# A change to a kernel

A Trainium2 kernel in raw Bass. Each change is traced through the code before it is run; then its result is given, and at the end why.

## The inputs

From the reference program:

~~~python
kernel_name = 'mk_decoder_preln_d1_seqx_r8_f648f7'
~~~

The reference program's inputs, by name, type and shape:

~~~text
x: float32 [16, 56, 128]
ctx_1024: float32 [16, 1500, 128]
mask_1x1xSxS2_if1: int32 [1, 1, 56, 1500]
L0_attn_in_proj_w: float32 [642, 128]
L0_attn_conv_w: float32 [384, 1, 4]
L0_attn_conv_b: float32 [384]
L0_attn_dt_bias: float32 [2]
L0_attn_A_log: float32 [2]
L0_attn_D_param: float32 [2]
L0_attn_norm_w: float32 [256]
L0_attn_out_proj_w: float32 [128, 256]
L0_xattn_wq: float32 [128, 128]
L0_xattn_bq: float32 [128]
L0_xattn_wk: float32 [128, 128]
L0_xattn_bk: float32 [128]
L0_xattn_wv: float32 [128, 128]
L0_xattn_bv: float32 [128]
L0_xattn_wo: float32 [128, 128]
L0_xattn_bo: float32 [128]
L0_ffn_ln1_w: float32 [128]
L0_ffn_ln2_w: float32 [128]
L0_ffn_wq: float32 [128, 128]
L0_ffn_wk: float32 [128, 128]
L0_ffn_wv: float32 [128, 128]
L0_ffn_wo: float32 [128, 128]
L0_ffn_gate_w: float32 [8, 128]
L0_ffn_w1: float32 [8, 256, 128]
L0_ffn_w2: float32 [8, 128, 256]
L0_ffn_w3: float32 [8, 256, 128]
~~~

## The kernel

This version passes the check below. Parts that the changes do not touch are left out, as marked.

~~~python
from contextlib import ExitStack
import concourse.bass as bass
from concourse import mybir
ALU = mybir.AluOpType
ACT = mybir.ActivationFunctionType
AX = mybir.AxisListType.X
F32 = mybir.dt.float32
F32R = mybir.dt.float32r
I32 = mybir.dt.int32
U32 = mybir.dt.uint32
U8 = mybir.dt.uint8
D = 128
B, S = 16, 56
TOK = B * S
PT = 2 * S
NP = B // 2
HALF = TOK // 2
CTX = 1500
CK = 125
NC = CTX // CK
KB = 500
NKB = CTX // KB
H, DK = 16, 8
GH = 4
NG = H // GH
GR = GH * DK
GQ = GH * S
STK = 3 * GR + 1
HQ = H * S
NT = HQ // 128
NU = NT * NKB
VH = DK + 1
VC = VH * (H + 2)
PVC = 5 * S
EPS = 1e-5
MASKED = -1e-9
DI, DS, HD = 256, 64, 128
MH = DI // HD
CONV = DI + 2 * DS
TAPS = 4
NE, FI = 8, 256
NF = FI // 128
SCALE = float(DK) ** -0.5
VGROUPS = [(t, VH * 3 * t, 3 * S * t, 3, 0) for t in range(4)] + \
          [(t, VH * (12 + 2 * t), S * (12 + 2 * t), 2, 3 * S) for t in range(2)]
ROW_STEPS = (9, 11)
VALUE_PARTS = [(slice(0, 128), slice(0, 3 * S)), (slice(0, 64), slice(3 * S, PVC))]
def widths(**kw):
    at, n = {}, 0
    for name, k in kw.items():
        at[name] = (n, k)
        n += k
    return at, n
CST, CST_N = widths(ident=128, spread=128, block=PVC, heads=H, groups=GH, start=PT, half=128, expert=NE)
MW, MW_N = widths(w_in=2 * DI + 2 * DS + MH, w_out=2 * D, norm=2, conv_b=1)
XW, XW_N = widths(wk=D, wv=D, bk=1, wo=2 * D, bv=2, wq3=NG * 3 * GR, wq=D, bq3=NG, bq=1)
FW, FW_N = widths(wq=D, wk=D, wv=D, wo=2 * D, gate=NE, ln1=1, ln2=1, w1=NE * FI, w3=NE * FI, w2=NE * NF * D)
class Batch:
    def __init__(self, reg, k):
        self.reg, self.k, self.parity = reg, k, k % 2
    def plus(self, n):
        return Batch(self.reg, self.k + n)
    def count(self, per, more=0):
        c = self.k * per + more
        return c if self.reg is None else self.reg * (2 * per) + c
    def buffer_count(self, per):
        c = (self.k // 2 + 1) * per
        return c if self.reg is None else self.reg * per + c
    def within(self, last):
        return self.reg is not None or 0 <= self.k < last
def wait(eng, sem, value):
    if not isinstance(value, int) or value > 0:
        eng.wait_ge(sem, value)
def in_register(eng, value):
    return value if isinstance(value, int) else eng.to_reg(value)
def build(nc, x, ctx_t, mask_t, mask_rows, cst_d, mw_d, xw_d, fw_d, conv_w, small, rows, out):
    es, context, early, query, cross, late = (ExitStack() for _ in range(6))
    with es:
        def sb(name, shape, dt=F32, where=es):
            return where.enter_context(nc.sbuf_tensor(name, shape, dt))
        def pb(name, shape):
            return es.enter_context(nc.psum_tensor(name, shape, F32))
        def sem(name):
            return es.enter_context(nc.semaphore(name))
        st = [pb(f"st{i}", [128, 2, 512]) for i in range(2)]
        mx = [pb(f"mx{i}", [128, 512]) for i in range(2)]
# ... lines 87 to 121 left out
        d_ident = sb("d_ident", [PT, MH, PT], where=early)
        xn = sb("xn", [PT, NP, D], where=early)
        u_tap = [sb(f"u_tap{k}", [D, B, S], where=early) for k in range(TAPS)]
        b_t, c_t = sb("b_t", [DS, TOK], where=early), sb("c_t", [DS, TOK], where=early)
        z_s = sb("z_s", [D, MH, TOK], where=early)
        x_s = sb("x_s", [PT, NP, DI], where=early)
        diag = sb("diag", [PT, NP, MH, PT], where=early)
        decay = sb("decay", [PT, NP * MH, PT], where=early)
        m_t = sb("m_t", [PT, NP, MH, PT], where=early)
        yg = sb("yg", [D, MH, TOK], where=early)
        sq = z_s
        dt_v, dt_e, dt_d, dt_z, dt_w, dt_q, dt_s, d_a = (
            sb(f"dt{i}", [PT, NP, MH], where=early) for i in range(8))
        early.close()
        k_stack[1] = sb("k_stack1", [STK, NG, CTX], F32R, cross)
        v_sb[1] = sb("v1", [CK, NC, VC], where=cross)
        q_stack = [sb(f"q_stack{i}", [STK, HQ], F32R, cross) for i in range(2)]
        q_all = sb("q_all", [D, TOK], F32R, cross)
        q_blk = [sb(f"q_blk{i}", [D, HQ], F32R, cross) for i in range(2)]
        q_parts = sb("q_parts", [3 * GR, NG, TOK], F32R, cross)
        part_max, row_max = sb("part_max", [128, NT, NKB], where=cross), sb("row_max", [128, NT], where=cross)
        neg_max = sb("neg_max", [128, NT], F32R, cross)
        u_mask, u_col = sb("u_mask", [128, PVC], where=cross), sb("u_col", [128, 2, S], where=cross)
        inv = sb("inv", [128, 2, S], where=cross)
        xn2, u2 = sb("xn2", [PT, NP, D], where=query), sb("u2", [D, TOK], where=query)
        q_f = [sb(f"q_f{i}", [3 * GR, TOK], where=query) for i in range(2)]
        query.close()
        p_sb = [sb(f"p{i}", [CK, HQ], where=cross) for i in range(3)]
        kept_rows = sb("kept_rows", [128, NT, CTX], U8, cross)
        kept_scores, masked_prob = sb("kept_scores", [128, KB], where=cross), sb("masked_prob", [128, HQ], where=cross)
        cross.close()
        context.close()
        xn3, sq3, rn3 = (sb(f"ffn{i}", [PT, NP, D], where=late) for i in range(3))
        f_t, fq_t, fk_t, r2_t = (sb(f"ffn_t{i}", [D, TOK], where=late) for i in range(4))
        fv = sb("fv", [128, NP, 2, VC], where=late)
        fqb = [sb(f"fqb{i}", [D, HQ], where=late) for i in range(B)]
        f_max = sb("f_max", [128, NP, NT, 2], where=late)
        f_neg = sb("f_neg", [128, NP, NT, 2], F32R, late)
        f_row = [sb(f"f_row{i}", [2, HQ], F32R, late) for i in range(2)]
        fp = [sb(f"fp{i}", [128, HQ], where=late) for i in range(2)]
        fu, fc = sb("fu", [128, 2, PVC], where=late), sb("fc", [128, 2, 2, S], where=late)
        f_inv = sb("f_inv", [128, 2, 2, S], where=late)
        h_t = [sb(f"h_t{i}", [128, NF, TOK], where=late) for i in range(2)]
        silu_a = [sb(f"silu_a{i}", [128, HALF], where=late) for i in range(2)]
        logits, top = sb("logits", [PT, NP, NE], where=late), sb("top", [PT, NP, 8], where=late)
        top_i, top_f = sb("top_i", [PT, NP, 8], U32, late), sb("top_f", [PT, NP, 2], where=late)
        gap2, e2, den2, r_1, r_2 = (sb(f"gate{i}", [PT, NP], where=late) for i in range(5))
        g_1, g_2, gates = (sb(f"gates{i}", [PT, NP, NE], where=late) for i in range(3))
        acc = sb("acc", [PT, NP, D], where=late)
        late.close()
        ld_x, ld_c, ld_w, ld_m, ld_s, ld_f = (sem(n) for n in ("ld_x", "ld_c", "ld_w", "ld_m", "ld_s", "ld_f"))
        ctx_in = [sem(f"ctx_in{i}") for i in range(2)]
        stacked = [sem(f"stacked{i}") for i in range(2)]
        k_ps, k_hi_done, k_lo_done = sem("k_ps"), sem("k_hi_done"), sem("k_lo_done")
        v_ps, v_done = sem("v_ps"), sem("v_done")
        q_blk_done, q_stack_done = sem("q_blk_done"), sem("q_stack_done")
        mx_ps, mx_read = sem("mx_ps"), sem("mx_read")
        max_done, neg_done = sem("max_done"), sem("neg_done")
        row_ps, row_done = sem("row_ps"), sem("row_done")
        st_ps, exp_done, pv_done = sem("st_ps"), sem("exp_done"), sem("pv_done")
        masked_done, half_fold, fold_done = sem("masked_done"), sem("half_fold"), sem("fold_done")
        den_ps, inv_done, o_done = sem("den_ps"), sem("inv_done"), sem("o_done")
        sig = {n: sem(n) for n in """
            const v_const stats_done aggr rstd_done xn u_ps u_mid tap dt_ps dt_in dt_abs dt_exp dt_scaled
            da_exp diag z_ps z_done bc_ps bc_done xc_ps x_done g_ps decay_ps decay m_half m_done y_ps yg sq
            o_ps ss_ps w_conv w_outn a_exp d_ident x1 u2_ps u2 q_ps q_f q_hi q_lo qa_ps qa bq
            x2_ps bv ss_done rn f_ps f_t fq_ps fq fk fv_ps fv fqb_even fqb_odd fmx_ps f_max f_neg frow_ps frow
            fst_ps fexp fpv_ps fu ffold_half ffold fden_ps f_inv fo fo_ps h1 r2_ps r2 lg_ps gap gexp gates
            ab_ps silu hid w2_ps w2_read fv_const""".split()}
        ld_k, any_done, flag_ps, flag_done = sem("ld_k"), sem("any_done"), sem("flag_ps"), sem("flag_done")
        raw_in, kept_done, part_done = sem("raw_in"), sem("kept_done"), sem("part_done")
        raw_exp, neg_spread, masked_prob_done = sem("raw_exp"), sem("neg_spread"), sem("masked_prob_done")
        def steps(eng, name):
            s, n = sem(name), [0]
            def step(ins):
                ins.then_inc(s, 1)
                n[0] += 1
                eng.wait_ge(s, n[0])
            return step
        def col(t, j):
            return t[:, j:j + 1]
        def bc(ap, shape, *at):
            for i in at:
                ap = ap.unsqueeze(i)
            return ap.broadcast_to(shape)
        flat_tap = [t[:, :, :].rearrange("p b s -> p (b s)") for t in u_tap]
        halves = [slice(0, HALF), slice(HALF, TOK)]
        def split(ap):
            return ap.rearrange("p (h n) -> p h n", h=2)
        block = es.enter_context(nc.Block())
        def pipeline(eng, iteration):
            iteration(Batch(None, 0))
            with eng.Fori(0, 6) as r:
                iteration(Batch(r, 1))
                iteration(Batch(r, 2))
            for k in range(13, B + 1):
                iteration(Batch(None, k))
        def by_mask(eng, cross_attention):
            eng.wait_ge(flag_done, 1)
            with eng.If(eng.value_load(flag[0:1, 0:1]) > 0):
                cross_attention(True)
            with eng.Else():
                cross_attention(False)
        def keys_read(b):
            return b.plus(1).count(NKB) if b.within(B) else B * NKB
        def fo_view(j, a):
            return o_all[:, a, j * PT:(j + 1) * PT]
        def units_of_step(s):
            return range(3) if s == 0 else range(2 * s + 1, min(2 * s + 3, NU))
# ... lines 231 to 237 left out
            def load_ctx(b):
                wait(sp, v_ps, b.plus(-1).count(NKB))
                sp.dma_start(ctx_sb[b.parity][:, :], ctx_t[:, bass.ds(b.count(CTX), CTX)]).then_inc(ctx_in[b.parity], 16)
            def stack_keys(b):
                split_done, used = in_register(sp, b.plus(1).count(NKB)), in_register(sp, b.plus(-1).count(NC))
                wait(sp, k_lo_done, split_done)
                wait(sp, st_ps, used)
                p = b.parity
                for n, part in enumerate((k_hi, k_lo, k_hi)):
                    for q in range(NG):
                        sp.dma_start(k_stack[p][n * GR:(n + 1) * GR, q, :].bitcast(F32),
                                     part[p][q * GR:(q + 1) * GR, :].bitcast(F32)).then_inc(stacked[p], 16)
# ... lines 250 to 260 left out
            def iteration(i):
                if i.plus(3).within(B):
                    load_ctx(i.plus(3))
                if i.plus(2).within(B):
                    stack_keys(i.plus(2))
# ... lines 266 to 270 left out
        def _(pe):
            def mm(o, lhs, rhs, start=True, stop=True):
                return pe.matmul(o, lhs, rhs, start=start, stop=stop, skip_group_check=True)
            def key_product(b, n):
                if n == 0:
                    wait(pe, ctx_in[b.parity], b.buffer_count(16))
                    if b.reg is None and b.k == 1:
                        wait(pe, v_done, NKB)
                    elif b.reg is not None or b.k > 1:
                        wait(pe, row_done, b.plus(-1).count(2))
                else:
                    wait(pe, k_lo_done, b.count(NKB, n))
                mm(ms[:, 0:KB], wk_t, ctx_sb[b.parity][:, n * KB:(n + 1) * KB]).then_inc(k_ps, 1)
# ... lines 284 to 296 left out
            def max_product(b, u):
                t, k = divmod(u, NKB)
                if u == 0:
                    wait(pe, q_blk_done, b.plus(1).count(1))
                    wait(pe, k_hi_done, b.plus(1).count(NKB))
                wait(pe, mx_read, b.count(NU, u - 1))
                mm(mx[(NU * b.parity + u) % 2][:, 0:KB], q_blk[b.parity][:, t * 128:(t + 1) * 128],
                   k_hi[b.parity][:, k * KB:(k + 1) * KB]).then_inc(mx_ps, 1)
            def row_product(b, n):
                wait(pe, neg_done, b.count(2, n + 1))
                if n == 1:
                    wait(pe, row_done, b.count(2, 1))
                elif b.reg is None and b.k == 0:
                    wait(pe, k_lo_done, 2 * NKB)
                else:
                    wait(pe, v_done, b.plus(1).count(NKB))
                ts = range(4) if n == 0 else range(4, NT)
                for t in ts:
                    last = mm(ms[0:1, (t - ts[0]) * 128:(t - ts[0] + 1) * 128], col(neg_max, t), ident_r[:, :])
                last.then_inc(row_ps, 1)
            def score_product(b, s):
                p = b.parity
                if s == 0:
                    wait(pe, stacked[p], b.buffer_count(16 * 3 * NG))
                    wait(pe, q_stack_done, b.plus(1).count(1))
                    wait(pe, row_done, b.plus(1).count(2))
                wait(pe, exp_done, b.count(NC, s - 1))
                for q in range(NG):
                    last = mm(st[s % 2][0:CK, q // 2, (q % 2) * GQ:(q % 2 + 1) * GQ],
                              k_stack[p][:, q, s * CK:(s + 1) * CK], q_stack[p][:, q * GQ:(q + 1) * GQ])
                last.then_inc(st_ps, 1)
            def pv_product(b, s):
                wait(pe, exp_done, b.count(NC, s + 1))
                if s == 0:
                    wait(pe, masked_done, b.count(2))
                    wait(pe, v_done, b.plus(1).count(NKB))
                for t, vc, qc, heads, oc in VGROUPS:
                    last = mm(pv[32 * t:32 * t + 32, oc:oc + heads * S], v_sb[b.parity][:, s, vc:vc + 32],
                              p_sb[s % 3][:, qc:qc + heads * S], start=(s == 0 and oc == 0), stop=(s == NC - 1))
                last.then_inc(pv_done, 1)
            def den_product(b):
                wait(pe, fold_done, b.plus(1).count(1))
                wait(pe, k_lo_done, keys_read(b.plus(3)))
                wait(pe, inv_done, b.count(1))
                mm(ms[:, 0:2 * S], spread, u_col[:, :, :].rearrange("p a q -> p (a q)")).then_inc(den_ps, 1)
# ... lines 342 to 370 left out
            pe.wait_ge(ld_c, 16)
            pe.wait_ge(sig["xn"], 1)
            for j in range(NP):
                last = pe.transpose(st[0][:, j // 4, (j % 4) * PT:(j % 4 + 1) * PT], xn[:, j, :], ident[0:PT, 0:PT])
            last.then_inc(sig["u_ps"], 1)
            pe.wait_ge(any_done, 1)
            mm(pv[0:1, 0:1], any_masked[:, :], ones[0:CK, 0:1]).then_inc(flag_ps, 1)
            for n in range(NKB):
                key_product(b1, n)
            pe.wait_ge(sig["u_mid"], 1)
            pe.wait_ge(ld_m, 16)
            for j in range(NP):
                last = mm(mx[0][0:PT, MH * j:MH * (j + 1)], flat_tap[3][:, j * PT:(j + 1) * PT],
                          w_in[:, 2 * DI + 2 * DS:])
            last.then_inc(sig["dt_ps"], 1)
            for c in range(MH):
                for h in range(2):
                    last = mm(st[c][:, h, 0:HALF], w_in[:, c * 128:(c + 1) * 128], flat_tap[3][:, halves[h]])
                last.then_inc(sig["z_ps"], 1)
            pe.wait_ge(sig["w_conv"], 1)
            pe.wait_ge(sig["tap"], TAPS - 1)
            for h in (1, 0):
                if h == 0:
                    pe.wait_ge(sig["dt_in"], 1)
                for k in range(TAPS):
                    last = mm(mx[h][:, 0:HALF], w_conv[:, k, DI:CONV], flat_tap[k][:, halves[h]],
                              start=(k == 0), stop=(k == TAPS - 1))
                last.then_inc(sig["bc_ps"], 1)
            pe.wait_ge(ld_s, 48)
            pe.wait_ge(sig["const"], 1)
            pe.wait_ge(sig["z_done"], 2)
            for j in range(NP):
# ... lines 403 to 437 left out
            last.then_inc(sig["ss_ps"], 1)
            pe.wait_ge(sig["xn"], 2)
            for j in range(NP):
                last = pe.transpose(st[0][:, j // 4, (j % 4) * PT:(j % 4 + 1) * PT], xn2[:, j, :], ident[0:PT, 0:PT])
# ... lines 442 to 446 left out
            for q in range(NG):
                wait(pe, sig["q_f"], q - 1)
                for h in range(2):
                    last = mm(st[(q + 1) % 2][0:3 * GR, h, 0:HALF], wq3[:, q * 3 * GR:(q + 1) * 3 * GR],
                              u2[:, halves[h]])
                last.then_inc(sig["q_ps"], 1)
# ... lines 453 to 460 left out
            for j in range(NP):
                o = mx[j // 4][0:PT, (j % 4) * D:(j % 4 + 1) * D]
                mm(o, ones[0:1, 0:PT], row_sb[:, DI:DI + D], stop=False)
                for a in range(2):
                    last = mm(o, o_all[:, a, j * PT:(j + 1) * PT], wo_rows[:, a * D:(a + 1) * D],
                              start=False, stop=(a == 1))
                if j % 4 == 3:
                    last.then_inc(sig["x2_ps"], 1)
            def transposed(src, out_sig):
                for j in range(NP):
                    last = pe.transpose(st[0][:, j // 4, (j % 4) * PT:(j % 4 + 1) * PT], src[:, j, :],
                                        ident[0:PT, 0:PT])
                last.then_inc(out_sig, 1)
            pe.wait_ge(sig["rn"], 1)
            transposed(rn3, sig["f_ps"])
            pe.wait_ge(sig["f_t"], 1)
            pe.wait_ge(ld_f, 16)
            for c, wgt in ((1, fwq), (0, fwk)):
                for h in range(2):
                    last = mm(st[c][:, h, 0:HALF], wgt, f_t[:, halves[h]])
                last.then_inc(sig["fq_ps"], 1)
            for j in range(NP):
                for a in range(2):
                    s = (2 * j + a) * S
                    last = mm(mx[j // 4][64 * a:64 * a + S, (j % 4) * D:(j % 4 + 1) * D], f_t[:, s:s + S], fwv)
            last.then_inc(sig["fv_ps"], 1)
            def self_max(j):
                if j == 0:
                    pe.wait_ge(sig["fk"], 1)
                    pe.wait_ge(sig["fv"], 4)
                pe.wait_ge(sig["fqb_even"], j + 1)
                pe.wait_ge(sig["fqb_odd"], j + 1)
                for a in range(2):
                    wait(pe, sig["f_max"], 2 * j + a - 1)
                    for t in range(NT):
                        last = mm(mx[a][:, t * S:(t + 1) * S], fqb[2 * j + a][:, t * 128:(t + 1) * 128],
                                  fk_t[:, (2 * j + a) * S:(2 * j + a + 1) * S])
                    last.then_inc(sig["fmx_ps"], 1)
            def self_row(j):
                pe.wait_ge(sig["f_neg"], j + 1)
                for n, ts in enumerate((range(4), range(4, NT))):
                    if j == 0:
                        pe.wait_ge(sig["f_max"], 2 * NP)
                    wait(pe, sig["frow"], 2 * j + n - 1)
                    for t in ts:
                        last = mm(mx[n][0:2, (t - ts[0]) * 128:(t - ts[0] + 1) * 128], f_neg[:, j, t, :],
                                  ident_r[:, :])
                    last.then_inc(sig["frow_ps"], 1)
            def self_scores(j):
                pe.wait_ge(sig["frow"], 2 * j + 2)
                wait(pe, sig["fexp"], j - 1)
                for h in range(2):
                    o = st[j % 2][:, h, 0:HALF]
                    mm(o, half_r[:, :], f_row[j % 2][:, halves[h]], stop=False)
                    for a in range(2):
                        last = mm(o[64 * a:64 * a + S], fk_t[:, (2 * j + a) * S:(2 * j + a + 1) * S],
                                  fqb[2 * j + a][:, halves[h]], start=False)
                last.then_inc(sig["fst_ps"], 1)
            def self_values(j):
                pe.wait_ge(sig["fexp"], j + 1)
                wait(pe, sig["fu"], 4 * j)
                wait(pe, sig["f_inv"], j)
                for a, bank in enumerate((pv, ms)):
                    for t, vc, qc, heads, oc in VGROUPS:
                        last = mm(bank[32 * t:32 * t + 32, oc:oc + heads * S], fv[:, j, a, vc:vc + 32],
                                  fp[j % 2][:, qc:qc + heads * S], start=(oc == 0))
                last.then_inc(sig["fpv_ps"], 1)
            def self_den(j):
                pe.wait_ge(sig["ffold"], j + 1)
                mm(ms[:, 0:4 * S], spread, fc[:, :, :, :].rearrange("p a b q -> p (a b q)")) \
                    .then_inc(sig["fden_ps"], 1)
            for j in range(NP):
                self_max(j)
            self_row(0)
            for j in range(NP + 2):
                if j + 1 < NP:
                    self_row(j + 1)
                if j < NP:
                    self_scores(j)
                if j >= 2:
                    self_den(j - 2)
                if 1 <= j <= NP:
                    self_values(j - 1)
            pe.wait_ge(sig["fo"], NP)
            for j in range(NP):
                for a in range(2):
                    last = mm(mx[j // 4][0:PT, (j % 4) * D:(j % 4 + 1) * D], fo_view(j, a), fwo[:, a * D:(a + 1) * D],
                              start=(a == 0), stop=(a == 1))
                if j % 4 == 3:
                    last.then_inc(sig["fo_ps"], 1)
            pe.wait_ge(sig["rn"], 2)
            transposed(rn3, sig["r2_ps"])
            pe.wait_ge(sig["r2"], 1)
            for j in range(NP):
                last = mm(ms[0:PT, j * NE:(j + 1) * NE], r2_t[:, j * PT:(j + 1) * PT], gate_t)
            last.then_inc(sig["lg_ps"], 1)
            out_banks = [mx[0], mx[1], pv, ms]
            def expert_in(e, n):
                c, h = divmod(n, 2)
                g = 4 * e + n
                wait(pe, sig["hid"], g - 1)
                for a, wgt in enumerate((w1_t, w3_t)):
                    last = mm(st[g % 2][:, a, 0:HALF], wgt[:, e * FI + c * 128:e * FI + (c + 1) * 128],
                              r2_t[:, halves[h]])
                last.then_inc(sig["ab_ps"], 1)
            def expert_out(e, q):
                bank = out_banks[(2 * e + q) % 4]
                pe.wait_ge(sig["hid"], 4 * e + 4)
                wait(pe, sig["w2_read"], NP * (e - 2) + 4 * q + 4)
                for j in range(4 * q, 4 * q + 4):
                    for c in range(NF):
                        last = mm(bank[0:PT, (j % 4) * D:(j % 4 + 1) * D], h_t[e % 2][:, c, j * PT:(j + 1) * PT],
                                  w2_t[:, (e * NF + c) * D:(e * NF + c + 1) * D], start=(c == 0), stop=(c == 1))
                last.then_inc(sig["w2_ps"], 1)
# ... lines 575 to 582 left out
        def _(dv):
            step = steps(dv, "dve_step")
            norms = [0]
            def layer_norm(t, normed, which):
                norms[0] += 1
                for j in range(NP):
                    dv.bn_stats(stats[:, j, :], t[:, j, :]).then_inc(sig["stats_done"], 1)
                dv.wait_ge(sig["stats_done"], NP * norms[0])
                for j in range(NP):
                    dv.bn_aggr(mv[:, j, :], stats[:, j, :]).then_inc(sig["aggr"], 1)
                dv.wait_ge(sig["aggr"], NP * norms[0])
                step(dv.tensor_tensor(normed[:, :, :], t[:, :, :], bc(mv[:, :, 0], [PT, NP, D], 2), ALU.subtract))
                dv.wait_ge(sig["rstd_done"], which)
                return dv.tensor_tensor(normed[:, :, :], normed[:, :, :], bc(rstd[:, :], [PT, NP, D], 2), ALU.mult)
            dv.memset(ones[:, :], 1.0).then_inc(sig["const"], 1)
            dv.memset(eps_col[:, :], EPS).then_inc(sig["const"], 1)
            step(dv.memset(masked_col[:, :], MASKED))
            for k in range(TAPS - 1):
                step(dv.memset(u_tap[k][:, :, 0:TAPS - 1 - k], 0.0))
            def key_low(b, n):
                c = slice(n * KB, (n + 1) * KB)
                wait(dv, k_hi_done, b.count(NKB, n + 1))
                dv.scalar_tensor_tensor(out=k_lo[b.parity][:, c], in0=ms[:, 0:KB], scalar=bk_col,
                                        in1=k_hi[b.parity][:, c].bitcast(F32), op0=ALU.add,
                                        op1=ALU.subtract).then_inc(k_lo_done, 1)
            dv.wait_ge(ld_x, 16)
            layer_norm(x_sb, xn, 1).then_inc(sig["xn"], 1)
            dv.wait_ge(ld_k, 16)
            step(dv.tensor_scalar(key_masked[:, :, :], key_mask[:, :, :], 0, None, ALU.is_equal))
            dv.tensor_reduce(any_masked[:, :], key_masked[:, :, :].rearrange("p c q -> p (c q)"), AX, ALU.max) \
                .then_inc(any_done, 1)
            dv.wait_ge(ld_c, 16)
            dv.tensor_copy(ident_r[:, :], ident).then_inc(sig["const"], 1)
            dv.tensor_copy(half_r[:, :], half_rows[0:2]).then_inc(sig["const"], 1)
            dv.wait_ge(ld_w, 16)
            dv.tensor_scalar(bq_s[:, :], xw[:, XW["bq3"][0]:XW["bq3"][0] + NG + 1], SCALE, None,
                             ALU.mult).then_inc(sig["bq"], 1)
            for n in range(NKB):
                key_low(Batch(None, 0), n)
            dv.wait_ge(sig["u_ps"], 1)
            dv.tensor_copy(split(flat_tap[3]), st[0][:, :, 0:HALF]).then_inc(sig["u_mid"], 1)
            dv.wait_ge(sig["u_mid"], 1)
            for k in (2, 1, 0):
                d = TAPS - 1 - k
                dv.tensor_copy(u_tap[k][:, :, d:S], u_tap[3][:, :, 0:S - d]).then_inc(sig["tap"], 1)
            for n in range(NKB):
                key_low(Batch(None, 1), n)
            dv.wait_ge(flag_ps, 1)
            dv.tensor_copy(flag[:, :], pv[0:1, 0:1]).then_inc(flag_done, 1)
            dv.wait_ge(sig["dt_ps"], 1)
            dv.wait_ge(ld_s, 48)
            dv.tensor_tensor(dt_v[:, :, :], mx[0][0:PT, 0:NP * MH].rearrange("p (j h) -> p j h", h=MH),
                             bc(small_sb[:, 1, :], [PT, NP, MH], 1), ALU.add).then_inc(sig["dt_in"], 1)
            dv.wait_ge(sig["dt_in"], 1)
            dv.scalar_tensor_tensor(out=dt_d[:, :, :], in0=dt_v[:, :, :], scalar=-1.0, in1=dt_v[:, :, :],
                                    op0=ALU.mult, op1=ALU.max).then_inc(sig["dt_abs"], 1)
            dv.wait_ge(sig["dt_exp"], 1)
            step(dv.tensor_scalar(dt_z[:, :, :], dt_e[:, :, :], 2.0, None, ALU.add))
            step(dv.reciprocal(dt_z[:, :, :], dt_z[:, :, :]))
# ... lines 642 to 653 left out
            dv.tensor_tensor(dt_d[:, :, :], dt_s[:, :, :], bc(a_exp[:, :], [PT, NP, MH], 1), ALU.mult) \
                .then_inc(sig["dt_scaled"], 1)
            dv.wait_ge(sig["da_exp"], 1)
            dv.tensor_tensor(diag[:, :, :, :], bc(d_a[:, :, :], [PT, NP, MH, PT], 3),
# ... lines 658 to 679 left out
            dv.wait_ge(sig["o_ps"], 1)
            dv.wait_ge(sig["rstd_done"], 2)
            for j in range(NP):
                dv.scalar_tensor_tensor(out=x_sb[:, j, :], in0=mx[j // 4][0:PT, (j % 4) * D:(j % 4 + 1) * D],
                                        scalar=col(rstd, j), in1=x_sb[:, j, :], op0=ALU.mult,
                                        op1=ALU.add).then_inc(sig["x1"], 1)
            dv.wait_ge(sig["x1"], NP)
            layer_norm(x_sb, xn2, 3).then_inc(sig["xn"], 1)
            dv.wait_ge(sig["u2_ps"], 1)
            dv.tensor_copy(split(u2[:, :]), st[0][:, :, 0:HALF]).then_inc(sig["u2"], 1)
            for q in range(NG):
                dv.wait_ge(sig["q_f"], q + 1)
# ... lines 692 to 712 left out
            def negate_max(b, n, masked):
                t = slice(0, 4) if n == 0 else slice(4, NT)
                wait(dv, part_done if masked else mx_read, b.count(NU, NKB * t.stop))
                dv.tensor_reduce(row_max[:, t], part_max[:, t, :], AX, ALU.max).then_inc(max_done, 1)
                wait(dv, max_done, b.count(2, n + 1))
                dv.tensor_scalar(neg_max[:, t], row_max[:, t], -1.0, -MASKED if masked else None, ALU.mult,
                                 *([ALU.add] if masked else [])).then_inc(neg_done, 1)
            def mask_probs(b, s):
                exps, spreads = in_register(dv, b.count(NC, s + 1)), in_register(dv, b.plus(1).count(1))
                dv.wait_ge(flag_done, 1)
                dv.wait_ge(raw_exp, exps)
                if s == 0:
                    dv.wait_ge(masked_prob_done, spreads)
                dv.copy_predicated(p_sb[s % 3][:, :].rearrange("p (h q) -> p h q", h=H),
                                   bc(key_masked[:, s, :], [CK, H, S], 1),
                                   masked_prob[0:CK, :].rearrange("p (h q) -> p h q", h=H)) \
                    .then_inc(exp_done, 1)
            def mask_values(b):
                wait(dv, pv_done, b.plus(1).count(NC))
                wait(dv, fold_done, b.count(1))
                for r, c in VALUE_PARTS:
                    dv.tensor_tensor(u_mask[r, c], pv[r, c], block_mask[r, c], ALU.mult).then_inc(masked_done, 1)
            def divide(b):
                wait(dv, den_ps, b.plus(1).count(1))
                dv.reciprocal(inv[:, :, :], ms[:, 0:2 * S].rearrange("p (a q) -> p a q", a=2)).then_inc(inv_done, 1)
                wait(dv, inv_done, b.plus(1).count(1))
                dv.tensor_tensor(o_all[:, :, bass.ds(b.count(S), S)], u_col[:, :, :], inv[:, :, :], ALU.mult) \
                    .then_inc(o_done, 1)
# ... lines 741 to 759 left out
            def cross_attention(masked):
                for u in range(NU):
                    read_max(Batch(None, 0), u, masked)
                for n in range(2):
                    negate_max(Batch(None, 0), n, masked)
                pipeline(dv, lambda i: iteration(i, masked))
# ... lines 766 to 775 left out
            def rms_norm(which):
                step(dv.tensor_tensor(sq3[:, :, :], xn3[:, :, :], xn3[:, :, :], ALU.mult))
                dv.tensor_reduce(ssum[:, :], sq3[:, :, :], AX, ALU.add).then_inc(sig["ss_done"], 1)
                dv.wait_ge(sig["rstd_done"], which)
                dv.tensor_tensor(rn3[:, :, :], xn3[:, :, :], bc(rstd[:, :], [PT, NP, D], 2), ALU.mult) \
                    .then_inc(sig["rn"], 1)
            rms_norm(5)
            dv.wait_ge(sig["fq_ps"], 2)
            dv.tensor_copy(split(fk_t[:, :]), st[0][:, :, 0:HALF]).then_inc(sig["fk"], 1)
            def odd_queries(j):
                if j == 0:
                    dv.wait_ge(sig["fq"], 1)
                dv.tensor_tensor(fqb[2 * j + 1][:, :].rearrange("p (h q) -> p h q", h=H),
                                 bc(fq_t[:, (2 * j + 1) * S:(2 * j + 2) * S], [D, H, S], 1),
                                 bc(head_mask, [D, H, S], 2), ALU.mult).then_inc(sig["fqb_odd"], 1)
            def self_max(j):
                for a in range(2):
                    dv.wait_ge(sig["fmx_ps"], 2 * j + a + 1)
                    dv.tensor_reduce(f_max[:, j, :, a], mx[a][:, 0:NT * S].rearrange("p (t k) -> p t k", k=S), AX,
                                     ALU.max).then_inc(sig["f_max"], 1)
                dv.wait_ge(sig["f_max"], 2 * j + 2)
                dv.tensor_scalar(f_neg[:, j, :, :], f_max[:, j, :, :], -1.0, None, ALU.mult).then_inc(sig["f_neg"], 1)
            def self_mask(j):
                dv.wait_ge(sig["fpv_ps"], j + 1)
                wait(dv, sig["ffold"], j)
                for a, bank in enumerate((pv, ms)):
                    for r, c in VALUE_PARTS:
                        dv.tensor_tensor(fu[r, a, c], bank[r, c], block_mask[r, c], ALU.mult).then_inc(sig["fu"], 1)
            def self_divide(j):
                dv.wait_ge(sig["fden_ps"], j + 1)
                dv.reciprocal(f_inv[:, :, :, :].rearrange("p a b q -> p (a b q)"), ms[:, 0:4 * S]) \
                    .then_inc(sig["f_inv"], 1)
                dv.wait_ge(sig["f_inv"], j + 1)
                dv.tensor_tensor(o_all[:, :, j * PT:(j + 1) * PT], fc[:, :, :, :].rearrange("p a b q -> p a (b q)"),
                                 f_inv[:, :, :, :].rearrange("p a b q -> p a (b q)"), ALU.mult) \
                    .then_inc(sig["fo"], 1)
# ... lines 812 to 844 left out
            def hidden(e, n):
                c, h = divmod(n, 2)
                g = 4 * e + n
                dv.wait_ge(sig["silu"], g + 1)
                wait(dv, sig["w2_ps"], 2 * (e - 1))
                dv.tensor_tensor(h_t[e % 2][:, c, halves[h]], silu_a[g % 2][:, :], st[g % 2][:, 1, 0:HALF],
                                 ALU.mult).then_inc(sig["hid"], 1)
            def add_expert(e, q):
                bank = [mx[0], mx[1], pv, ms][(2 * e + q) % 4]
                dv.wait_ge(sig["w2_ps"], 2 * e + q + 1)
                for j in range(4 * q, 4 * q + 4):
                    wait(dv, sig["w2_read"], NP * (e - 1) + j + 1)
                    dv.scalar_tensor_tensor(out=acc[:, j, :], in0=bank[0:PT, (j % 4) * D:(j % 4 + 1) * D],
                                            scalar=gates[:, j, e:e + 1], in1=acc[:, j, :], op0=ALU.mult,
                                            op1=ALU.add).then_inc(sig["w2_read"], 1)
# ... lines 860 to 866 left out
        def _(ac):
            step = steps(ac, "act_step")
            def rstd_of(src, scale):
                step(ac.activation(lnv[:, :], src, ACT.Ln, bias=eps_col[0:PT], scale=scale))
                ac.activation(rstd[:, :], lnv[:, :], ACT.Exp, scale=-0.5).then_inc(sig["rstd_done"], 1)
            def key_high(b, n):
                wait(ac, k_ps, b.count(NKB, n + 1))
                ac.activation(k_hi[b.parity][:, n * KB:(n + 1) * KB], ms[:, 0:KB], ACT.Identity, bias=bk_col) \
                    .then_inc(k_hi_done, 1)
            def take_values(b, n):
                wait(ac, v_ps, b.count(NKB, n + 1))
                dst = v_sb[b.parity][:, 4 * n:4 * n + 4, 0:VH * H].rearrange("p c (h e) -> p c h e", e=VH)
                ac.copy(dst[:, :, :, 0:DK], ms[0:CK, :].rearrange("p (c h e) -> p c h e", c=4, e=DK)) \
                    .then_inc(v_done, 1)
            def take_row(b, n):
                wait(ac, row_ps, b.count(2, n + 1))
                c = slice(0, 512) if n == 0 else slice(512, HQ)
                ac.copy(q_stack[b.parity][3 * GR:STK, c], ms[0:1, 0:c.stop - c.start]).then_inc(row_done, 1)
            def exponentials(b, s, masked):
                wait(ac, st_ps, b.count(NC, s + 1))
                wait(ac, pv_done, b.count(NC, s - 2))
                ac.activation(split(p_sb[s % 3][:, :]), st[s % 2][0:CK, :, 0:HALF], ACT.Exp) \
                    .then_inc(raw_exp if masked else exp_done, 1)
            def masked_exponential(b):
                wait(ac, neg_spread, b.plus(1).count(1))
                t = masked_prob[:, :]
                ac.activation(t, t, ACT.Exp, bias=masked_col[:, :]).then_inc(masked_prob_done, 1)
            ac.wait_ge(sig["const"], 2)
            ac.wait_ge(sig["aggr"], NP)
            rstd_of(mv[:, :, 1], 1.0)
            ac.wait_ge(ld_s, 48)
            ac.activation(a_exp[:, :], small_sb[:, 0, :], ACT.Exp).then_inc(sig["a_exp"], 1)
            ac.wait_ge(ld_w, 16)
            for n in range(NKB):
                key_high(Batch(None, 0), n)
            ac.wait_ge(sig["v_const"], 2)
            for n in range(NKB):
                take_values(Batch(None, 0), n)
            for n in range(NKB):
                key_high(Batch(None, 1), n)
            ac.wait_ge(sig["dt_abs"], 1)
            ac.activation(dt_e[:, :, :], dt_d[:, :, :], ACT.Exp, scale=-1.0).then_inc(sig["dt_exp"], 1)
            ac.wait_ge(sig["dt_scaled"], 1)
            ac.activation(d_a[:, :, :], dt_d[:, :, :], ACT.Exp, scale=-1.0).then_inc(sig["da_exp"], 1)
            ac.wait_ge(ld_m, 16)
            for c in range(MH):
                ac.wait_ge(sig["z_ps"], c + 1)
                ac.activation(split(z_s[:, c, :]), st[c][:, :, 0:HALF], ACT.Silu).then_inc(sig["z_done"], 1)
            for n, h in enumerate((1, 0)):
                ac.wait_ge(sig["bc_ps"], n + 1)
# ... lines 917 to 919 left out
            for c in range(2):
                ac.wait_ge(sig["xc_ps"], c + 1)
                ac.activation(x_s[:, 4 * c:4 * c + 4, :].rearrange("p (a b) d -> p a (b d)", a=2),
                              st[c][0:PT, :, :], ACT.Silu).then_inc(sig["x_done"], 1)
            ac.wait_ge(sig["yg"], 2)
            ac.activation(sq[:, :, :], yg[:, :, :], ACT.Square).then_inc(sig["sq"], 1)
            ac.wait_ge(sig["ss_ps"], 1)
            rstd_of(pv[0:PT, 0:NP], 1.0 / DI)
            ac.wait_ge(sig["aggr"], 2 * NP)
            rstd_of(mv[:, :, 1], 1.0)
            ac.wait_ge(sig["bq"], 1)
            ac.wait_ge(sig["qa_ps"], 1)
            for h in range(2):
                ac.activation(q_all[:, halves[h]], mx[h][:, 0:HALF], ACT.Identity, bias=bq_s[:, NG:NG + 1],
                              scale=SCALE).then_inc(sig["qa"], 1)
            for q in range(NG):
                ac.wait_ge(sig["q_ps"], q + 1)
                wait(ac, sig["q_lo"], q - 1)
                ac.activation(split(q_f[q % 2][:, :]), st[(q + 1) % 2][0:3 * GR, :, 0:HALF], ACT.Identity,
                              bias=bq_s[0:3 * GR, q:q + 1], scale=SCALE).then_inc(sig["q_f"], 1)
            def iteration(i, masked):
                for s in range(NC):
# ... lines 942 to 948 left out
                        key_high(i.plus(2), s)
                    if 5 <= s < 5 + NKB and i.plus(1).within(B):
                        if i.reg is None and i.k == 0 and s == 5:
                            ac.wait_ge(sig["v_const"], 5)
                        take_values(i.plus(1), s - 5)
                    if s == ROW_STEPS[0] and i.plus(1).within(B):
                        take_row(i.plus(1), 0)
            for n in range(2):
                take_row(Batch(None, 0), n)
            by_mask(ac, lambda masked: pipeline(ac, lambda i: iteration(i, masked)))
            ac.wait_ge(sig["aggr"], 3 * NP)
            rstd_of(mv[:, :, 1], 1.0)
            ac.wait_ge(sig["ss_done"], 1)
            rstd_of(ssum[:, :], 1.0 / D)
            ac.wait_ge(ld_f, 16)
            ac.wait_ge(sig["f_ps"], 1)
            ac.activation(split(f_t[:, :]), st[0][:, :, 0:HALF], ACT.Copy, scale=ln1).then_inc(sig["f_t"], 1)
            ac.wait_ge(sig["fq_ps"], 1)
            ac.activation(split(fq_t[:, :]), st[1][:, :, 0:HALF], ACT.Copy, scale=SCALE).then_inc(sig["fq"], 1)
            ac.wait_ge(sig["fv_ps"], 1)
            ac.wait_ge(sig["fv_const"], 3)
            for c in range(2):
                for a in range(2):
                    r = slice(64 * a, 64 * a + S)
                    dst = fv[r, 4 * c:4 * c + 4, a, 0:VH * H].rearrange("p c (h e) -> p c h e", e=VH)
                    ac.copy(dst[:, :, :, 0:DK], mx[c][r, :].rearrange("p (c h e) -> p c h e", c=4, e=DK)) \
                        .then_inc(sig["fv"], 1)
            def self_take_row(j):
                for n in range(2):
                    ac.wait_ge(sig["frow_ps"], 2 * j + n + 1)
                    wait(ac, sig["fst_ps"], j - 1)
                    c = slice(0, 512) if n == 0 else slice(512, HQ)
                    ac.copy(f_row[j % 2][:, c], mx[n][0:2, 0:c.stop - c.start]).then_inc(sig["frow"], 1)
            self_take_row(0)
            for j in range(NP):
                if j + 1 < NP:
                    self_take_row(j + 1)
                ac.wait_ge(sig["fst_ps"], j + 1)
                wait(ac, sig["fpv_ps"], j - 1)
                ac.activation(split(fp[j % 2][:, :]), st[j % 2][:, :, 0:HALF], ACT.Exp).then_inc(sig["fexp"], 1)
            ac.wait_ge(sig["ss_done"], 2)
            rstd_of(ssum[:, :], 1.0 / D)
            ac.wait_ge(sig["r2_ps"], 1)
            ac.activation(split(r2_t[:, :]), st[0][:, :, 0:HALF], ACT.Copy, scale=ln2).then_inc(sig["r2"], 1)
            ac.wait_ge(sig["gap"], 1)
            ac.activation(e2[:, :], gap2[:, :], ACT.Exp).then_inc(sig["gexp"], 1)
            for g in range(4 * NE):
                ac.wait_ge(sig["ab_ps"], g + 1)
                wait(ac, sig["hid"], g - 1)
                ac.activation(silu_a[g % 2][:, :], st[g % 2][:, 0, 0:HALF], ACT.Silu).then_inc(sig["silu"], 1)
        @block.gpsimd
        def _(po):
            def value_ones(t, s, count):
                po.memset(t, 0.0).then_inc(s, 1)
                po.wait_ge(s, count)
                po.memset(t.rearrange("p c (h e) -> p c h e", e=VH)[:, :, :, DK:VH], 1.0).then_inc(s, 1)
                po.wait_ge(s, count + 1)
            value_ones(v_sb[0][:, :, :], sig["v_const"], 1)
            po.wait_ge(ld_m, 16)
            po.wait_ge(ld_s, 48)
# ... lines 1009 to 1018 left out
            po.wait_ge(sig["d_ident"], MH)
            po.memset(k_stack[0][3 * GR:STK, :, :].bitcast(F32), 1.0).then_inc(sig["v_const"], 1)
            po.wait_ge(sig["v_const"], 3)
            def block_queries(b):
                wait(po, mx_ps, b.plus(-1).count(NU))
                po.tensor_tensor(q_blk[b.parity][:, :].rearrange("p (h q) -> p h q", h=H),
                                 bc(q_all[:, bass.ds(b.count(S), S)].bitcast(F32), [D, H, S], 1),
                                 bc(head_mask, [D, H, S], 2), ALU.mult).then_inc(q_blk_done, 1)
                wait(po, q_blk_done, b.plus(1).count(1))
            def stack_queries(b):
                wait(po, st_ps, b.plus(-1).count(NC))
                po.tensor_tensor(q_stack[b.parity][0:3 * GR, :].rearrange("p (g h q) -> p g h q", g=NG, h=GH),
                                 bc(q_parts[:, :, bass.ds(b.count(S), S)].bitcast(F32), [3 * GR, NG, GH, S], 2),
                                 bc(group_mask[0:3 * GR], [3 * GR, NG, GH, S], 1, 3), ALU.mult) \
                    .then_inc(q_stack_done, 1)
                wait(po, q_stack_done, b.plus(1).count(1))
            def fold(b):
                wait(po, masked_done, b.plus(1).count(2))
                wait(po, o_done, b.count(1))
                po.tensor_tensor(u_col[:, 0, :], u_mask[:, 0:S], u_mask[:, S:2 * S], ALU.add).then_inc(half_fold, 1)
                wait(po, half_fold, b.count(2, 1))
                po.tensor_tensor(u_col[0:64, 1, :], u_mask[0:64, 3 * S:4 * S], u_mask[0:64, 4 * S:5 * S],
                                 ALU.add).then_inc(half_fold, 1)
                wait(po, half_fold, b.plus(1).count(2))
                po.tensor_tensor(u_col[:, 0, :], u_col[:, 0, :], u_mask[:, 2 * S:3 * S], ALU.add) \
                    .then_inc(fold_done, 1)
            po.wait_ge(sig["x1"], NP)
            value_ones(v_sb[1][:, :, :], sig["v_const"], 4)
            po.memset(k_stack[1][3 * GR:STK, :, :].bitcast(F32), 1.0).then_inc(sig["v_const"], 1)
            po.wait_ge(sig["v_const"], 6)
            po.memset(u_col[64:128, 1, :], 1.0).then_inc(sig["v_const"], 1)
            po.wait_ge(sig["v_const"], 7)
            po.wait_ge(sig["qa"], 2)
            block_queries(Batch(None, 0))
# ... lines 1053 to 1055 left out
            def keep_rows():
                raw_rows = kept_scores[:, :].bitcast(I32)
                for u in range(NU):
                    t, k = divmod(u, NKB)
                    first, c = t * 128 % S, slice(k * KB, (k + 1) * KB)
                    po.dma_start(raw_rows, mask_rows[first:first + 128, c]).then_inc(raw_in, 16)
                    po.wait_ge(raw_in, 16 * (u + 1))
                    po.tensor_scalar(kept_rows[:, t, c], raw_rows, 0, 0, ALU.is_equal, ALU.is_equal).then_inc(kept_done, 1)
                    po.wait_ge(kept_done, u + 1)
            def spread_neg(b):
                rows, used = in_register(po, b.plus(1).count(2)), in_register(po, b.count(NC))
                po.wait_ge(flag_done, 1)
                wait(po, row_done, rows)
                wait(po, exp_done, used)
                po.partition_broadcast(masked_prob[:, :], q_stack[b.parity][3 * GR:STK, :].bitcast(F32)) \
                    .then_inc(neg_spread, 1)
                wait(po, neg_spread, b.plus(1).count(1))
            def iteration(i, masked):
                if i.plus(-1).within(B):
                    fold(i.plus(-1))
                if i.plus(2).within(B):
                    block_queries(i.plus(2))
                if i.plus(1).within(B):
                    stack_queries(i.plus(1))
                    if masked:
                        spread_neg(i.plus(1))
            def cross_attention(masked):
                if masked:
                    keep_rows()
                    spread_neg(Batch(None, 0))
                pipeline(po, lambda i: iteration(i, masked))
# ... lines 1087 to 1097 left out
            def even_queries(j):
                po.tensor_tensor(fqb[2 * j][:, :].rearrange("p (h q) -> p h q", h=H),
                                 bc(fq_t[:, 2 * j * S:(2 * j + 1) * S], [D, H, S], 1),
                                 bc(head_mask, [D, H, S], 2), ALU.mult).then_inc(sig["fqb_even"], 1)
            def self_fold(j):
                po.wait_ge(sig["fu"], 4 * j + 4)
                wait(po, sig["fo"], j)
                po.tensor_tensor(fc[:, 0, :, :], fu[:, :, 0:S], fu[:, :, S:2 * S], ALU.add) \
                    .then_inc(sig["ffold_half"], 1)
                po.wait_ge(sig["ffold_half"], 2 * j + 1)
                po.tensor_tensor(fc[0:64, 1, :, :], fu[0:64, :, 3 * S:4 * S], fu[0:64, :, 4 * S:5 * S], ALU.add) \
                    .then_inc(sig["ffold_half"], 1)
                po.wait_ge(sig["ffold_half"], 2 * j + 2)
                po.tensor_tensor(fc[:, 0, :, :], fc[:, 0, :, :], fu[:, :, 2 * S:3 * S], ALU.add) \
                    .then_inc(sig["ffold"], 1)
# ... lines 1113 to 1117 left out
def kernel(**inputs):
# ... lines 1119 to 1123 left out
    def pack(layout, n, **parts):
        t = np.zeros((128, n), f32)
        for name, (at, k) in layout.items():
            p = parts[name].reshape(parts[name].shape[0], -1)
            t[:p.shape[0], at:at + k] = p
        return t
    def value_rows(w):
        t = np.zeros((2, 128) + w.shape[1:], f32)
        for tile, _, _, heads, oc in VGROUPS:
            for n in range(heads):
                r = 32 * tile + VH * n
                head = 3 * tile + n if oc == 0 else 12 + 2 * tile + n
                t[0 if oc == 0 else 1, r:r + DK] = w[head * DK:(head + 1) * DK]
        return np.ascontiguousarray(np.moveaxis(t, 0, 1))
# ... lines 1138 to 1173 left out
    arrays = {
# ... lines 1175 to 1177 left out
        "mask_rows": np.tile(mask, (4, 1)),
# ... lines 1179 to 1184 left out
    args = [nc.dram_tensor("in_" + k, v.shape, mybir.dt.from_np(v.dtype), kind="ExternalInput").ap()
            for k, v in arrays.items()]
    y = nc.dram_tensor("out_y", (TOK, D), F32, kind="ExternalOutput").ap()
# ... lines 1188 to 1191 left out
~~~

## The check

Each version is built for the chip and then run in the instruction-level simulator with its race detector on. The run must end, and the outputs must be finite and agree with the reference within bounds. A version can fail by a data race, a semaphore race, a deadlock, NaN or inf, wrong values, a read of memory that it has not written, or a refusal by the build. The simulator fills memory that was never written with NaN and refuses most reads of bytes that still belong to an earlier tile. The race detector takes semaphore waits and drains, with what follows from them, as order. Queue order serves between TensorE's matmuls and transposes, except in the row-tile case below; on another engine it does not order a compute instruction's write after an earlier compute instruction's read, whatever the distance. It also counts as data races, when nothing orders them, two engines on one PSUM bank and 32-partition quadrant, reads included; two matmuls from different row tiles of one tiling mode into one bank and quadrant; and two Pool instructions in which different Q7 cores both read or both write the same 16 partitions, the cores being counted from each operand's start partition. A wait on an engine's compute instruction covers its earlier compute instructions. Most reads of SBUF or PSUM bytes last written under another tensor's name are refused, padding included.

## Change 1, to the kernel above

~~~diff
--- before.py
+++ after.py
@@ -155,6 +155,8 @@
         f_t, fq_t, fk_t, r2_t = (sb(f"ffn_t{i}", [D, TOK], where=late) for i in range(4))
         fv = sb("fv", [128, NP, 2, VC], where=late)
         fqb = [sb(f"fqb{i}", [D, HQ], where=late) for i in range(B)]
+        fk_hi = sb("fk_hi", [D, TOK], F32R, late)
+        fqb_hi = [sb(f"fqb_hi{i}", [D, HQ], F32R, late) for i in range(4)]
         f_max = sb("f_max", [128, NP, NT, 2], where=late)
         f_neg = sb("f_neg", [128, NP, NT, 2], F32R, late)
         f_row = [sb(f"f_row{i}", [2, HQ], F32R, late) for i in range(2)]
@@ -182,7 +184,7 @@
         masked_done, half_fold, fold_done = sem("masked_done"), sem("half_fold"), sem("fold_done")
         den_ps, inv_done, o_done = sem("den_ps"), sem("inv_done"), sem("o_done")
         sig = {n: sem(n) for n in """
-            const v_const stats_done aggr rstd_done xn u_ps u_mid tap dt_ps dt_in dt_abs dt_exp dt_scaled
+            fk_hi fq_hi const v_const stats_done aggr rstd_done xn u_ps u_mid tap dt_ps dt_in dt_abs dt_exp dt_scaled
             da_exp diag z_ps z_done bc_ps bc_done xc_ps x_done g_ps decay_ps decay m_half m_done y_ps yg sq
             o_ps ss_ps w_conv w_outn a_exp d_ident x1 u2_ps u2 q_ps q_f q_hi q_lo qa_ps qa bq
             x2_ps bv ss_done rn f_ps f_t fq_ps fq fk fv_ps fv fqb_even fqb_odd fmx_ps f_max f_neg frow_ps frow
@@ -486,15 +488,14 @@
             last.then_inc(sig["fv_ps"], 1)
             def self_max(j):
                 if j == 0:
-                    pe.wait_ge(sig["fk"], 1)
+                    pe.wait_ge(sig["fk_hi"], 1)
                     pe.wait_ge(sig["fv"], 4)
-                pe.wait_ge(sig["fqb_even"], j + 1)
-                pe.wait_ge(sig["fqb_odd"], j + 1)
                 for a in range(2):
+                    pe.wait_ge(sig["fq_hi"], 2 * j + a + 1)
                     wait(pe, sig["f_max"], 2 * j + a - 1)
                     for t in range(NT):
-                        last = mm(mx[a][:, t * S:(t + 1) * S], fqb[2 * j + a][:, t * 128:(t + 1) * 128],
-                                  fk_t[:, (2 * j + a) * S:(2 * j + a + 1) * S])
+                        last = mm(mx[a][:, t * S:(t + 1) * S], fqb_hi[2 * (j % 2) + a][:, t * 128:(t + 1) * 128],
+                                  fk_hi[:, (2 * j + a) * S:(2 * j + a + 1) * S])
                     last.then_inc(sig["fmx_ps"], 1)
             def self_row(j):
                 pe.wait_ge(sig["f_neg"], j + 1)
@@ -531,6 +532,7 @@
                     .then_inc(sig["fden_ps"], 1)
             for j in range(NP):
                 self_max(j)
+            pe.wait_ge(sig["fk"], 1)
             self_row(0)
             for j in range(NP + 2):
                 if j + 1 < NP:
@@ -973,6 +975,12 @@
                     dst = fv[r, 4 * c:4 * c + 4, a, 0:VH * H].rearrange("p c (h e) -> p c h e", e=VH)
                     ac.copy(dst[:, :, :, 0:DK], mx[c][r, :].rearrange("p (c h e) -> p c h e", c=4, e=DK)) \
                         .then_inc(sig["fv"], 1)
+            ac.activation(split(fk_hi[:, :]), st[0][:, :, 0:HALF], ACT.Copy).then_inc(sig["fk_hi"], 1)
+            for j in range(NP):
+                for a, blocks in enumerate((sig["fqb_even"], sig["fqb_odd"])):
+                    ac.wait_ge(blocks, j + 1)
+                    wait(ac, sig["fmx_ps"], 2 * j + a - 3)
+                    ac.copy(fqb_hi[2 * (j % 2) + a][:, :], fqb[2 * j + a][:, :]).then_inc(sig["fq_hi"], 1)
             def self_take_row(j):
                 for n in range(2):
                     ac.wait_ge(sig["frow_ps"], 2 * j + n + 1)
~~~

### Trace

1. The diff, hunk by hunk.
 - SBUF: `fk_hi` [128, 896] F32R and four `fqb_hi` [128, 896] F32R, in the `late` stack, before `f_max`.
 - Semaphores: `fk_hi` and `fq_hi` join `sig`.
 - PE `self_max`: the wait on `fk` becomes one on `fk_hi`. The waits on `fqb_even` and `fqb_odd` become `fq_hi >= 2j+a+1`. The operands become `fqb_hi[2*(j%2)+a]` and `fk_hi`. Output banks stay `mx[0]` and `mx[1]`.
 - PE, after all `self_max`: a new wait on `fk`.
 - ACT: a read of `st[0]` into `fk_hi`, then 16 copies of `fqb` into `fqb_hi`, placed after the `fv` copies and before `self_take_row`.

2. Space. The growth is 3584 + 4 * 3584 = 17920 bytes per partition. The printed late tensors come to about 137.4 KB before the change: `fqb` 57344, `f_t` and its kin 14336, `h_t` 14336, `xn3` and its kin 12288, `fv` 10368, `f_row` and `fp` 14336, and smaller ones. After it they come to about 155.3 KB. `late` opens after `context.close()`. The cross phase also holds large tensors, with `k_stack`, `v_sb`, `q_stack`, `q_parts`, `p_sb` and `kept_rows` among them, roughly 125 KB plus the context and key buffers near 36 KB. Which stack holds some of those is in omitted lines, so the exact total cannot be formed. The late phase appears no larger than the phase that already fits.

3. Operand legality. `ac.activation(split(fk_hi[:, :]), st[0][:, :, 0:HALF], ACT.Copy)` reads [128, 2, 448] from PSUM and writes [128, 2, 448] to SBUF. `ac.copy(fqb_hi..., fqb...)` is SBUF to SBUF, 896 elements on each side. An ACT write into F32R already occurs in `q_all`. The matmul takes F32R on both sides: stationary 128 columns, moving 56. Each output is 56 columns of a bank at `t * S`; seven make 392, within 512. Nothing here is refused on the printed facts.

4. Slots of `fqb_hi`. With g = 2j+a, the slot is 2*(j%2)+a = g mod 4. The previous user is g-4, whose matmuls signal `fmx_ps` = g-3. ACT has `wait(ac, sig["fmx_ps"], 2 * j + a - 3)`.
 - g = 0 to 3: no wait is needed.
 - g = 4: wait 1.
 - g = 9 (j=4, a=1): wait 6, slot 1, previous user g = 5.
 - g = 15: wait 12, slot 3, previous user g = 11.
 The overwrite is therefore ordered after the read, closed by that wait.

5. Reads of `fqb_hi`. PE waits `fq_hi >= g+1`, and ACT increments `fq_hi` once per copy in g order. For g = 0 the value is 1, for g = 9 it is 10, for g = 15 it is 16. ACT itself waits `fqb_even >= j+1` for a = 0 and `fqb_odd >= j+1` for a = 1, which covers `fqb[2j+a]`. All 896 columns and 128 partitions are written under the new name before the matmul reads them.

6. Is there a cycle? ACT at g needs `fmx_ps` g-3; PE at g needs `fq_hi` g+1 and `f_max` g-1. DVE supplies `f_max` g-1 after `fmx_ps` g-1. The chain always points to a smaller g, or to ACT's copy of the same g, which precedes it. ACT starts this loop only after the `fv` copies, which need `fv_ps` and `fv_const`; PE has already issued the `fv` matmuls by then. `self_take_row(0)` follows the loop and needs `frow_ps` 1, issued by `self_row(0)` after all `self_max`. `fk` comes from DVE with only `fq_ps >= 2` as its wait. No cycle is seen in these lines.

7. Do the later users of `fqb` and `fk_t` in `self_scores` keep their order? PE reads `fqb[2*j+a]` in F32. By then it has waited `fq_hi` 16, and ACT waited the even and odd blocks before that, so the order follows transitively. `fk_t` is covered by the new `pe.wait_ge(sig["fk"], 1)`.

8. The new read of `st[0]`: is the data there? PE loops `for c, wgt in ((1, fwq), (0, fwk))`, so `fq_ps` = 1 is `st[1]` and `fq_ps` = 2 is `st[0]`. ACT explicitly waits only `fq_ps >= 1`, then `fv_ps >= 1`. The `fv` matmuls are issued after those of `st[0]`, and a wait on an engine's compute instruction covers its earlier compute instructions. The contents are therefore the finished keys, closed by `ac.wait_ge(sig["fv_ps"], 1)`.

9. Who else touches `st[0]` at that time? DVE has
 `dv.wait_ge(sig["fq_ps"], 2)`
 `dv.tensor_copy(split(fk_t[:, :]), st[0][:, :, 0:HALF]).then_inc(sig["fk"], 1)`.
 It reads both banks of `st[0]` on all 128 partitions. ACT's new activation reads the same two banks on the same partitions. The Trainium skill's PSUM page says that two different engines on one bank and quadrant collide, ScalarE reads against VectorE reads included, and that reads may return wrong data.
 Is there an order from DVE's copy to ACT's read? ACT's waits since then are `fq_ps` 1, `fv_ps` 1 and `fv_const` 3. PE's `fv` matmuls wait for nothing from DVE after `f_t`, so `fv_ps` does not carry `fk`. `fv_const` is raised in omitted lines and counts constant fills of `fv`; nothing printed ties it to `fk`. Neither ACT nor PE waits on `fk` before the new read: the old `pe.wait_ge(sig["fk"], 1)` lies after the `fv` matmuls and is now later still.
 Is there an order the other way? DVE's copy waits only `fq_ps` 2, and `fk_hi` is waited on by PE alone. No printed order exists in either direction.

10. Does timing save it? ACT runs the `fq` copy and four `fv` copies first, so DVE probably finishes earlier. That is elapsed time and no semaphore edge; the race detector takes waits and drains as order. The pair remains unordered.

11. Next writer of `st[0]`. `self_scores(0)` waits `frow >= 2`; ACT issues those rows after its `fk_hi` read, and the wait covers the earlier ACT instruction. The DVE read is covered by the new `fk` wait. That side is closed.

12. `mx` banks. `self_max(0)` writes `mx[0]` after `fv` 4, so ACT's reads are finished. The new ACT copies touch only SBUF, so there is no contact with DVE's reduces over `mx`.

13. Values. The maximum is now taken over F32R-rounded products, while the scores stay F32. The maximum is only subtracted before `Exp` and cancels in the division, so a slight difference should not exceed bounds.

14. Weighing. The only fault found is the pair of unordered reads of both `st[0]` banks by ACT (`fk_hi`) and DVE (`fk_t`), on all quadrants. It is present on every schedule that the detector judges by waits. A leftover uncertainty is an unseen edge through `fv_const`, and the SBUF total. The forecast is a data race on PSUM.

Verdict before the run: it fails with a data race (chance of passing: 7 in 100).

### Result

The version failed with a data race.

~~~text
PsumBankConflict: PSUM bank conflict (core 0): Activation READ(st0) and the earlier DVE READ(st0) both use PSUM bank 0, partitions 0-31, and nothing orders them: the earlier instruction is DVE instruction #661 and engine Activation is only synchronized with DVE instructions through #660.
Prior Instruction I-4646 : DVE TensorCopy wait:S[fq_ps]>=2 out=[dt.float32@ffn_t2_set:[[896, 128], [1, 896]]] in=[dt.float32@st0_set:[[1024, 128], [512, 2], [1, 448]]]  update:S[fk]++1
Current Instruction I-5957 : ACT Activation out=[dt.float32r@fk_hi_set:[[896, 128], [1, 896]]] in=[dt.float32@st0_set:[[1024, 128], [512, 2], [1, 448]], 0, 1, 0] func=ActivationFunctionType.Copy  update:S[fk_hi]++1
~~~

## Trying a fix

Step 9 found this fault: DVE instruction #661, I-4646, is the copy of `st0` into `fk_t` that raises `fk`, and Activation's I-5957 is the new read into `fk_hi`. Activation is synchronized only through #660, so it lacks a wait for `fk` at 1 before that read.

~~~diff
--- before.py
+++ after.py
@@ -976,4 +976,5 @@
                     ac.copy(dst[:, :, :, 0:DK], mx[c][r, :].rearrange("p (c h e) -> p c h e", c=4, e=DK)) \
                         .then_inc(sig["fv"], 1)
+            ac.wait_ge(sig["fk"], 1)
             ac.activation(split(fk_hi[:, :]), st[0][:, :, 0:HALF], ACT.Copy).then_inc(sig["fk_hi"], 1)
             for j in range(NP):
~~~

The wait puts the Activation read of both `st0` banks after the DVE copy. That copy needs only `fq_ps` 2, which PE raises without anything from the new loop, so no cycle arises. `fk` is raised once, so 1 is its full count. The remaining risk is a second fault that the first hid: the F32R rounding of the maximum, or an order in left-out lines around the `fqb` blocks. Both look unlikely. Chance of passing: 88 in 100.

The patched version passed the check.

The pass confirms that `ac.wait_ge(sig["fk"], 1)` orders the two reads of `st0`, without deadlock or wrong values; the patched version was not run on a chip. This cures the fault, since ACT's read now follows DVE's finished copy. It gives up only the freedom of the `fk_hi` read, and of the ACT work behind it, to start before that copy ends. The rounded maximum of the change stays whole.

## Why change 1 failed

The deciding rule is that two engines' reads of one PSUM bank and quadrant conflict unless waits or drains, or what follows from them, order the two. It is in the check's description and in the Trainium skill's page on PSUM. In the passing kernel ACT never reads `st[0]` at this point.

On a chip the same page reports an error and mostly wrong data when ScalarE and VectorE reads of one bank and quadrant overlap. ACT first runs the `fq` copy and four `fv` copies, so the reads may never overlap in practice; that is not run.

The trace in hindsight. Step 9 decided it: it set both `st[0]` readers side by side and found no `fk` in ACT's waits.

The sums of step 2 hold. The printed late tensors come to 137376 bytes, and 17920 more make 155296.

The message settles the doubt over `fv_const`, which rested on left-out lines: no edge from DVE's copy reached ACT. The SBUF doubt is settled too, as the failing version was built and simulated. The patched version, with the same new tensors, also supports steps 4 to 7 and 13 for the simulator.

To carry over. When a change adds an engine's access to a PSUM bank, list every other engine's access to that bank in the same 32-partition quadrants, reads included, and look for an order between the two by waits or drains, direct or through another engine; a shared wait on the producing matmul gives none.
